# A change to a kernel

A Trainium2 kernel in raw Bass. Each change is traced through the code before it is run; then its result is given, and at the end why.

## The inputs

The reference program's inputs, by name, type and shape:

~~~text
L0_attn_x: float32 [8, 512, 128]
L0_attn_w_q: float32 [128, 1024]
L0_attn_w_kv: float32 [128, 2048]
L0_attn_w_out: float32 [1024, 128]
L0_attn_b_out: float32 [128]
L0_attn_sort_w: float32 [1, 12, 128, 64]
L0_ffn_attn_nw: float32 [128]
L0_ffn_attn_nb: float32 [128]
L0_ffn_wg: float32 [128, 8]
L0_ffn_inter_w: float32 [8, 128, 512]
L0_ffn_inter_b: float32 [8, 512]
L0_ffn_output_w: float32 [8, 512, 128]
L0_ffn_output_b: float32 [8, 128]
L0_ffn_res_inter_w: float32 [128, 512]
L0_ffn_res_inter_b: float32 [512]
L0_ffn_res_output_w: float32 [512, 128]
L0_ffn_res_output_b: float32 [128]
L0_ffn_res_coef: float32 [128, 2]
~~~

## The kernel

This version passes the check below. Parts that the changes do not touch are left out, as marked.

~~~python
from contextlib import ExitStack
import concourse.bass as bass
from concourse import mybir
F32 = mybir.dt.float32
BF16 = mybir.dt.bfloat16
I32 = mybir.dt.int32
ALU = mybir.AluOpType
ACT = mybir.ActivationFunctionType
AX_X = mybir.AxisListType.X
P = 128
TILES = 32
D = 128
DH = 64
HEADS = 16
LOCAL_HEADS = 4
SORT_HEADS = HEADS - LOCAL_HEADS
BUCKETS = 64
W = 8
SEQ = BUCKETS * W
TURNS = 4
TOK = 2 * SEQ
CHUNKS = 4
UNITS = 16
GROUPS = 8
WIN = 10 * W
WIDE = 12 * W
HALF = 32
HALF_WIDE = 9 * W
PAD = W + SEQ + 3 * W
EXPERTS = 8
CAP = 512
INTER = 512
ROW_RB1 = EXPERTS * INTER // P
ROW_NW = ROW_RB1 + INTER // P
ROW_NB = ROW_NW + 1
VEC = ROW_NB + 1
OUT_OF_SEQUENCE = -1.0e30
INVERSE_ROOT_SEED = 0x5F3759DF
PART = TILES // TURNS
ROW = D + 4
BLOCK = PART * ROW
def view(t, part, nparts, offset, dims):
    row = t.shape[1]
    return bass.AP(tensor=t, offset=part * row + offset, ap=[[row, nparts]] + dims)
def layer_norm_stats(nc, link, x, stats, small, n, eps, var_ready, wide=PART, at=0):
    for t in range(n):
        last = nc.vector.bn_stats(stats[:, 6 * t:6 * t + 6], x(t))
    link(last)
    st = stats[:, 0:6 * n].rearrange("p (t s) -> p s t", s=6)
    mean, _, a, b, v = (small[:, i * wide + at:i * wide + at + n] for i in range(5))
    nc.vector.tensor_tensor(a, st[:, 1, :], st[:, 4, :], ALU.add)
    nc.vector.tensor_tensor(b, st[:, 1, :], st[:, 4, :], ALU.subtract)
    link(nc.vector.tensor_tensor(v, st[:, 2, :], st[:, 5, :], ALU.add))
    nc.vector.tensor_scalar(mean, a, 0.5, None, ALU.mult)
    nc.vector.tensor_scalar(v, v, 1.0 / D, eps, ALU.mult, ALU.add)
    link(nc.vector.tensor_tensor(b, b, b, ALU.mult))
    nc.vector.scalar_tensor_tensor(v, b, 0.25, v, ALU.mult, ALU.add).then_inc(var_ready, 1)
def layer_norm_scale(nc, link, small, n, wide=PART):
    _, rstd, a, b, v = (small[:, i * wide:i * wide + n] for i in range(5))
    link(nc.vector.tensor_scalar(a.bitcast(I32), v.bitcast(I32), 1, None, ALU.logical_shift_right))
    link(nc.vector.tensor_scalar(rstd.bitcast(I32), a.bitcast(I32), -1, INVERSE_ROOT_SEED, ALU.mult, ALU.add))
    nc.vector.tensor_scalar(a, v, -0.5, None, ALU.mult)
    for _ in range(3):
        link(nc.vector.tensor_tensor(b, rstd, rstd, ALU.mult))
        link(nc.vector.tensor_tensor(b, b, a, ALU.mult))
        link(nc.vector.scalar_tensor_tensor(rstd, b, 1.5, rstd, ALU.add, ALU.mult))
def layer_norm_rows(nc, small, out, x, n, wide=PART):
    for t in range(n):
        last = nc.vector.tensor_scalar(out(t), x(t), small[:, t:t + 1], small[:, wide + t:wide + t + 1],
                                       ALU.subtract, ALU.mult)
    return last
EMPTIED_BY = {"xt": "act", "at": "act", "gates": "dve", "prefix": "dve", "feats": "act", "v": "act", "k": "act", "rt": "act", "q": "act", "kn": "act", "vr": "act",
              "logits": "dve", "kr": "dve", "out": "dve"}
NEXT_AFTER = {("softmax", 0): [("next norm", "stats")], ("softmax", 8): [("next norm", 0)], ("values", 8): [("next norm", 1)],
              ("softmax", 10): [("next bias",)]}
NORM_AFTER = {("softmax", 1): [("ffn norm", "x1")], ("softmax", 3): [("ffn norm", "scale y")],
# ... lines 77 to 84 left out
    def four(name, c):
        return [(name, c, n) for n in range(4)]
# ... lines 87 to 124 left out
def first_plan():
    four = range(4)
    return ([("v", 0, n) for n in four] + [("feats", g) for g in range(3)] + [("k", 0, n) for n in four] +
            [("logits", 0), ("logits", 1), ("R",)] + [("q", 0, n) for n in four])
class Banks:
    def __init__(self, steps, base, it=None, per_turn=None):
        self.order = [s for s in steps if s[0] in EMPTIED_BY]
        self.base, self.it, self.per_turn = base, it, per_turn
        self.count = {"full": 0, "act": 0, "dve": 0}
        self.nth = {}
        for job in self.order:
            who = EMPTIED_BY[job[0]]
            self.nth[job] = (self.count["full"], self.count[who])
            self.count["full"] += 1
            self.count[who] += 1
    def value(self, which, n):
        v = self.base[which] + n
        return v if self.it is None else self.it * self.per_turn[which] + v
    def total(self):
        return {k: self.base[k] + self.count[k] for k in self.base}
def dispatch_tensors(nc, A):
    if "disp" not in A:
        A["disp"] = nc.dram_tensor("disp", (EXPERTS * CAP + TOK, ROW), F32, kind="Internal").ap()
        A["moe"] = nc.dram_tensor("moe", (TILES * P + EXPERTS * CAP, D), F32, kind="Internal").ap()
        A["at"] = nc.dram_tensor("at", (TURNS, P, TOK), F32, kind="Internal").ap()
    return A["disp"], A["moe"], A["at"]
def residual_weights(x_sb):
    return x_sb[:, 0:INTER], x_sb[:, INTER:INTER + INTER // P * D]
class Gating:
    LINKS = 15
    def __init__(self, nc, ctx, tag, n):
        def sb(name, cols, dt=F32):
            return ctx.enter_context(nc.sbuf_tensor(f"{name}_{tag}", [P, cols], dt))
        E = EXPERTS
# ... lines 159 to 169 left out
    def bcast(self, col, k):
        return col.unsqueeze(2).to_broadcast([P, self.n, k])
    def make_constants(self, link):
        g, E, n = self.nc.gpsimd, EXPERTS, self.n
        g.memset(self.upper[:, :], 1.0)
        g.memset(self.ones[:, :], 1.0)
        g.memset(self.chosen_bf[:, :], 0.0)
        g.iota(self.slot_i[:, :], pattern=[[P, n]], base=E * CAP, channel_multiplier=1)
        g.iota(self.counts_i[:, 0:E], pattern=[[-1, E]], base=E, channel_multiplier=0)
        link(g.iota(self.counts_i[:, E:2 * E], pattern=[[CAP, E]], base=0, channel_multiplier=0))
        link(g.affine_select(out=self.upper[:, :], in_=self.upper[:, :], compare_op=ALU.is_gt, fill=0.0, base=0,
                             pattern=[[1, P]], channel_multiplier=-1))
        g.tensor_copy(self.spare[:, :], self.slot_i[:, :])
        g.tensor_copy(self.rank[:, :], self.counts_i[:, 0:E])
        g.tensor_copy(self.first_slot[:, :], self.counts_i[:, E:2 * E])
    def shift(self, link, logits):
        v, E, n = self.nc.vector, EXPERTS, self.n
        lg = logits[:, 0:n * (E + 2)].rearrange("p (t e) -> p t e", e=E + 2)
        v.tensor_reduce(self.gmax, lg[:, :, 0:E], AX_X, ALU.max)
        link(v.tensor_reduce(self.cmax, lg[:, :, E:E + 2], AX_X, ALU.max))
        v.tensor_tensor(self.gt[:, :, 0:E], lg[:, :, 0:E], self.bcast(self.gmax, E), ALU.subtract)
        return v.tensor_tensor(self.gt[:, :, E:E + 2], lg[:, :, E:E + 2], self.bcast(self.cmax, 2), ALU.subtract)
    def choose(self, link, live):
        v, E, n, gt = self.nc.vector, EXPERTS, self.n, self.gt
        rank = view(self.rank, 0, P, 0, [[0, n], [1, E]])
        w1 = self.work1[:, :].rearrange("p (t e) -> p t e", e=E)
        w2 = self.work2[:, :].rearrange("p (t e) -> p t e", e=E)
# ... lines 197 to 209 left out
    def prefix(self, bank):
        t, E, n = self.nc.tensor, EXPERTS, self.n
        t.matmul(bank[:, 0:(n + 1) * E], self.upper[:, :], self.chosen_bf[:, :], start=True, stop=False)
        for k in range(1, n + 1):
            last = t.matmul(bank[:, k * E:(n + 1) * E], self.ones[:, :], self.chosen_bf[:, 0:(n + 1 - k) * E],
                            start=False, stop=(k == n))
        return last
    def locate(self, link, bank, carry):
        v, E, n = self.nc.vector, EXPERTS, self.n
        w2 = self.work2[:, :].rearrange("p (t e) -> p t e", e=E)
        link(v.tensor_tensor(w2, bank[:, 0:n * E].rearrange("p (t e) -> p t e", e=E),
                             carry.unsqueeze(1).to_broadcast([P, n, E]), ALU.add))
        return v.tensor_tensor(carry, carry, bank[:, n * E:(n + 1) * E], ALU.add)
    def slots(self, link, share_out, c0_out):
        v, E, n, gt = self.nc.vector, EXPERTS, self.n, self.gt
        w1 = self.work1[:, :].rearrange("p (t e) -> p t e", e=E)
        w2 = self.work2[:, :].rearrange("p (t e) -> p t e", e=E)
# ... lines 227 to 238 left out
def attention_block(nc, ctx, x_sb, ident, vecs, w_gate, base_dram, A):
    def sb(name, cols, dt=F32):
        return ctx.enter_context(nc.sbuf_tensor(name, [P, cols], dt))
    def psum(name, cols):
        return ctx.enter_context(nc.psum_tensor(name, [P, cols], F32))
    def sem(name):
        return ctx.enter_context(nc.semaphore(name))
# ... lines 246 to 259 left out
    KEYS = 2 * TOK + 64
# ... lines 261 to 278 left out
    bn = sb("bn", 6 * PART)
    ln_small = sb("ln_small", 10 * PART)
# ... lines 281 to 283 left out
    G = Gating(nc, ctx, "a", PART)
# ... lines 285 to 288 left out
    WORK_BANKS = 3
# ... lines 290 to 292 left out
    ps_o = psum("ps_o", 512)
# ... lines 294 to 299 left out
    consts_ready = sem("consts_ready")
# ... lines 301 to 304 left out
    base_ready = sem("base_ready")
    rows_ready = sem("rows_ready")
# ... lines 307 to 318 left out
    var_ready = sem("var_ready")
# ... lines 320 to 348 left out
    o_full = sem("o_full")
    o_done = sem("o_done")
    xg = x_sb[:, :].rearrange("p (t r) -> p t r", r=ROW)[:, PART:, 0:D]
    WIDE_LN = 2 * PART
    yr = y_rows[:, :].rearrange("p (t r) -> p t r", r=ROW)
    def x_tiles(block, t, n):
        cols = x_sb[:, bass.ds(block * BLOCK + t * ROW, n * ROW)]
        return cols.rearrange("p (t r) -> p t r", r=ROW)[:, :, 0:D]
    FIRST, TURN, LAST = first_plan(), plan(range(CHUNKS), True), plan(range(CHUNKS), False)
# ... lines 358 to 360 left out
    def first_banks():
        return Banks(FIRST, before_first)
    def turn_banks(it):
        return Banks(TURN, before_turns, it, per_turn)
    def last_banks():
        return Banks(LAST, {k: before_turns[k] + (TURNS - 1) * per_turn[k] for k in per_turn})
    def own_keys(c, pp, cols):
        return view(keys, 0, P, (2 * KEYS if c % 2 else 0) + pp * TOK, cols)
    def own_first(c):
        return c % 2 == 0
    def mixed_keys(pp, cols):
        return view(keys, 0, P, KEYS + pp * TOK, cols)
    def spread(u):
        if u < 4:
            shape, src, m, n = (GROUPS, 4, 24), [[24, GROUPS], [0, 4], [1, 24]], (mask_loc, [[0, GROUPS], [24, 4], [1, 24]]), WIDE
        else:
            a = 2 * GROUPS
            shape, src, m, n = (a, W, W), [[W, a], [0, W], [1, W]], (mask_sort, [[0, a], [W, W], [1, W]]), P
        return nc.vector.tensor_tensor(p_wide[:, 0:GROUPS * n].rearrange("p (a m b) -> p a m b", m=shape[1], b=shape[2]),
                                       view(probs, 0, P, 0, src), view(m[0], 0, P, 0, m[1]), ALU.mult)
    def full(eng, banks, job):
        eng.wait_ge(work_full, banks.value("full", banks.nth[job][0] + 1))
    def emptied(eng, banks, job):
        who = EMPTIED_BY[job[0]]
        eng.wait_ge(work_act if who == "act" else work_dve, banks.value(who, banks.nth[job][1] + 1))
    def bank(banks, job):
        o = banks.nth[job][0] % WORK_BANKS * 512
        return work[:, o:o + 512]
# ... lines 389 to 392 left out
        def load_x(i):
            sp.dma_start(xg[:, PART * i:PART * (i + 1), :], xd[:, PART * i:PART * (i + 1), :]).then_inc(x_loaded[i], 16)
# ... lines 395 to 411 left out
        def local_values(banks):
            emptied(sp, banks, ("v", 0, 3))
            for b in range(2):
                for g in range(GROUPS):
                    lo = 1 if g == 0 else 0
                    hi = 9 if g == GROUPS - 1 else 10
                    src = BUCKETS * b + GROUPS * g - 1
                    sp.dma_start(view(vals[0], lo * W, (hi - lo) * W, (b * GROUPS + g) * 256, [[1, 256]]),
                                 view(v_nat, src + lo, hi - lo, 0, [[256, W], [1, 256]])).then_inc(loc_loaded, 16)
# ... lines 421 to 449 left out
        w1, w2 = residual_weights(x_sb)
# ... lines 451 to 461 left out
        def link(ins):
            done[0] += 1
            ins.then_inc(pool_chain, 1)
            pool.wait_ge(pool_chain, done[0])
# ... lines 466 to 505 left out
        def add_bias(block):
            xv = x_tiles(block, 0, PART)
            nc.gpsimd.tensor_tensor(xv, xv, view(bias_out, 0, P, 0, [[0, PART], [1, D]]), ALU.add).then_inc(x_biased, 1)
# ... lines 509 to 539 left out
        def transposed(n):
            act.wait_ge(xt_full, n + 1)
            src = work[:, n * 512:n * 512 + 512]
            nc.scalar.copy(xn_cur[:, n * 512:n * 512 + 512], src)
            nc.scalar.copy(view(xn_turned, 0, P, 64 * n, [[P, W], [1, 64]]), src.rearrange("p (u t) -> p t u", t=W)).then_inc(xt_done, 1)
        def turn(it, steps, banks):
            def empty(job, dst, src):
                full(act, banks, job)
                nc.scalar.copy(dst, src).then_inc(work_act, 1)
# ... lines 549 to 635 left out
    def _(dve):
        done = [0]
        def link(ins):
            done[0] += 1
            ins.then_inc(dve_chain, 1)
            dve.wait_ge(dve_chain, done[0])
        def normalise_first():
            dve.wait_ge(x_loaded[0], 16)
            layer_norm_stats(nc, link, lambda t: xg[:, t, :], bn, ln_small, PART, 1e-5, var_ready, WIDE_LN)
            dve.wait_ge(var_ready, 1)
            layer_norm_scale(nc, link, ln_small, PART, WIDE_LN)
            for half in range(2):
                t0 = 4 * half
                layer_norm_rows(nc, ln_small[:, 4 * half:], lambda t: xn_nat[:, (t0 + t) * D:(t0 + t + 1) * D],
                                lambda t: xg[:, t0 + t, :], 4, WIDE_LN).then_inc(xn_ready, 1)
            dve.wait_ge(xn_ready, 2)
        def bucket_sums():
            nc.vector.tensor_reduce(xsum_cur[:, :], xn_cur[:, :].rearrange("p (b w) -> p b w", w=W), AX_X,
                                    ALU.add).then_inc(xsum_ready, 1)
        def turn(it, steps, banks):
            rmax, rsum, rinv = (rstat[:, 16 * k:16 * k + SORT_HEADS] for k in range(3))
            hs = [(0, 8), (8, 12)]
            R_LINKS = 4
            NORM_LINKS = 2 * (3 + 11) + 3
            def rlink(k, ins):
                ins.then_inc(r_link, 1)
                dve.wait_ge(r_link, it * R_LINKS + (R_LINKS + k + 1))
# ... lines 663 to 683 left out
            def shifted_scores(u):
# ... lines 685 to 701 left out
                dve.wait_ge(s_done, it * UNITS + (u + 1))
                nc.vector.tensor_reduce(dst, src, AX_X, ALU.add).then_inc(picked, 1)
                dve.wait_ge(picked, it * UNITS + (u + 1))
                if u < 4:
                    nc.vector.tensor_tensor(sv, sv, edge[:, :], ALU.add).then_inc(edge_done, 1)
                    dve.wait_ge(edge_done, it * 4 + (u + 1))
                nc.vector.tensor_reduce(stat[:, 0:GROUPS], sv3, AX_X, ALU.max).then_inc(max_done, 1)
# ... lines 709 to 711 left out
            def probabilities(u):
                k = 24 if u < 4 else 16
                sv3 = shifted[:, 0:GROUPS * k].rearrange("p (g k) -> p g k", k=k)
                dve.wait_ge(exped, it * UNITS + (u + 1))
                nc.vector.tensor_reduce(stat[:, GROUPS:2 * GROUPS], sv3, AX_X, ALU.add).then_inc(sum_done, 1)
                dve.wait_ge(sum_done, it * UNITS + (u + 1))
                nc.vector.reciprocal(stat[:, 2 * GROUPS:3 * GROUPS], stat[:, GROUPS:2 * GROUPS]).then_inc(inv_done, 1)
# ... lines 719 to 726 left out
            def norm_link(ins):
                norm_links[0] += 1
                ins.then_inc(norm_chain, 1)
                dve.wait_ge(norm_chain, it * NORM_LINKS + norm_links[0])
            def ffn_norm(part):
                def x(t):
                    return x_sb[:, bass.ds(it * BLOCK + t * ROW, D)]
                def y(t):
                    return yr[:, t, 0:D]
# ... lines 736 to 740 left out
                elif part == "y":
                    dve.wait_ge(rows_free, it + 1)
                    layer_norm_rows(nc, ln_small, y, x, PART, WIDE_LN).then_inc(y_ready, 1)
                elif part == "of y":
                    dve.wait_ge(y_ready, it + 1)
# ... lines 746 to 749 left out
                else:
                    dve.wait_ge(base_ready, it + 1)
                    layer_norm_rows(nc, ln_small, y, y, PART, WIDE_LN).then_inc(rows_ready, 1)
            def next_norm(part):
                def x(t):
                    return x_sb[:, bass.ds((it + 2) * BLOCK + t * ROW, D)]
                if part == "stats":
                    layer_norm_stats(nc, norm_link, x, bn, ln_small, PART, 1e-5, next_var, WIDE_LN, PART)
                    dve.wait_ge(next_var, it + 1)
                else:
                    layer_norm_rows(nc, ln_small[:, PART + 4 * part:], lambda t: xn_nat[:, (4 * part + t) * D:(4 * part + t + 1) * D],
                                    lambda t: x(4 * part + t), 4, WIDE_LN).then_inc(xn_ready, 1)
            gate_links = [0]
            def gate_link(ins):
                gate_links[0] += 1
                ins.then_inc(gate_chain, 1)
                dve.wait_ge(gate_chain, it * Gating.LINKS + gate_links[0])
# ... lines 767 to 780 left out
            for step in steps:
# ... lines 782 to 804 left out
                elif step[0] == "out":
# ... lines 806 to 810 left out
                    nc.vector.tensor_tensor(xs, xs, bank(banks, step).rearrange("p (t d) -> p t d", d=D),
                                            ALU.add).then_inc(work_dve, 1)
        normalise_first()
        dve.wait_ge(xt_done, 2)
        bucket_sums()
        dve.wait_ge(consts_ready, 1)
        turn(-1, FIRST, first_banks())
        dve.wait_ge(consts_ready, 2)
        for i in range(1, TURNS):
            dve.wait_ge(x_loaded[i], 16)
# ... lines 821 to 824 left out
    def _(pe):
        def transposed(n):
            pe.wait_ge(xn_ready, n + 1)
            for t in range(4):
                T = 4 * n + t
                last = nc.tensor.transpose(work[:, T * P:T * P + P], xn_nat[:, T * D:T * D + D], ident[:, :])
            last.then_inc(xt_full, 1)
        def turn(it, steps, banks):
            def free_bank(job):
                n = banks.nth[job][0]
                if n >= WORK_BANKS:
                    emptied(pe, banks, banks.order[n - WORK_BANKS])
                elif n == 0 and steps is not FIRST:
                    pe.wait_ge(work_act, banks.value("act", 0))
                    pe.wait_ge(work_dve, banks.value("dve", 0))
                return bank(banks, job)
# ... lines 841 to 863 left out
            def to_keys(u):
                pe.wait_ge(p_spread, it * UNITS + (u + 1))
                if u:
                    pe.wait_ge(e_done, it * UNITS + u)
                n = WIDE if u < 4 else P
                for g in range(GROUPS):
                    last = nc.tensor.transpose(ps_e[0:n, g * P:g * P + P], p_wide[:, g * n:g * n + n], ident[:, :])
                last.then_inc(e_full, 1)
            def values(u):
# ... lines 873 to 879 left out
                if u:
                    pe.wait_ge(o_done, it * UNITS + u)
                n = P if c else WIN
                for g in range(GROUPS):
                    for j in range(2):
                        o = (b * GROUPS + g) * 256 + (2 * pp + j) * 64
                        p = p_t[u % 2][0:n, g * P:(g + 1) * P].rearrange("k (h j q) -> k j h q", h=2, j=2)
                        last = nc.tensor.matmul(ps_o[64 * j:64 * j + 64, g * 64:g * 64 + 64], vals[c % 2][0:n, o:o + 64],
                                                p[:, j], start=True, stop=True)
                last.then_inc(o_full, 1)
            for step in steps:
                kind = step[0]
# ... lines 892 to 908 left out
                elif kind == "at":
                    n = step[1]
                    if n == 0:
                        pe.wait_ge(rows_ready, it + 1)
                    w = free_bank(step)
                    for t in range(4):
# ... lines 915 to 926 left out
                elif kind == "xt":
# ... lines 928 to 930 left out
                    for t in range(4):
                        T = 4 * n + t
# ... lines 933 to 1000 left out
                elif kind == "out":
                    c, n = step[1:]
                    if n == 0:
                        pe.wait_ge(o_done, it * UNITS + (4 * c + 4))
                    w = free_bank(step)
                    for t in range(4):
# ... lines 1007 to 1019 left out
        pe.wait_ge(ffn_loaded, 96)
        pe.wait_ge(consts_ready, 2)
        with pe.Fori(0, TURNS - 1) as it:
            turn(it, TURN, turn_banks(it))
        turn(TURNS - 1, LAST, last_banks())
def feed_forward_block(nc, ctx, x_sb, ident, vecs, w_gate, base_dram, A, out):
    def sb(name, cols, dt=F32):
        return ctx.enter_context(nc.sbuf_tensor(name, [P, cols], dt))
    def psum(name, cols):
        return ctx.enter_context(nc.psum_tensor(name, [P, cols], F32))
    def sem(name):
        return ctx.enter_context(nc.semaphore(name))
    E = EXPERTS
    CH = INTER // P
    GRP = TILES // 4
    KNOWN = GRP - 2
    H_BANKS = CH
    PIECES = 8
    moe_sb = sb("moe_sb", TILES * D)
    y_rows = sb("y_rows_b", BLOCK)
    a_t = sb("a_t", TILES * P)
    res_w1, res_w2 = residual_weights(x_sb)
    w1 = [sb(f"w1_{i}", INTER) for i in range(2)]
    w2 = [sb(f"w2_{i}", CH * D) for i in range(2)]
    b2 = sb("b2", E * D)
    res_b2 = sb("res_b2", D)
    cols = sb("cols", VEC)
    bn = sb("bn_b", 6 * PART)
    ln_small = sb("ln_small_b", 5 * PART)
    c0 = sb("c0", TILES)
    sending = sb("sending", 1)
    G = Gating(nc, ctx, "b", PART)
    carry = x_sb[:, TOK:TOK + E]
    h_t = [sb(f"h_t{i}", CH * 512) for i in range(2)]
# ... lines 1054 to 1056 left out
    xe_t = [sb(f"xe_t{i}", CAP) for i in range(2)]
    eo = [sb(f"eo{i}", 512) for i in range(2)]
    disp, moe, at_dram = dispatch_tensors(nc, A)
    ps_t = psum("ps_t", 1024)
    ps_h = psum("ps_h", H_BANKS * 512)
    ps_o = psum("ps_o_b", 1024)
    ps_g, ps_l = ps_t[:, 0:512], ps_t[:, 512:1024]
    mlp_in = sem("mlp_in")
    b2_in = sem("b2_in")
    at_in = [sem(f"at_in{i}") for i in range(TURNS)]
    consts_ready = sem("consts_ready_b")
    eo_ready = sem("eo_ready")
    eo_link = sem("eo_link")
    pool_chain = sem("pool_chain_b")
    dve_chain = sem("dve_chain_b")
    var_ready = sem("var_ready_b")
    base_ready = sem("base_ready_b")
    ids_ready = sem("ids_ready_b")
    rows_ready = sem("rows_ready_b")
# ... lines 1076 to 1086 left out
    h_full = sem("h_full")
    h_done = sem("h_done")
    o_full = sem("o_full_b")
    o_done = sem("o_done_b")
# ... lines 1091 to 1095 left out
    xt_full = sem("xt_full_b")
    xt_done = sem("xt_done_b")
    sent = [sem(f"sent{i}") for i in range(2)]
    res_added = sem("res_added")
    moe_in = [sem(f"moe_in{i}") for i in range(PIECES)]
    fin = sem("fin")
    stored = sem("stored")
    rg = x_sb[:, :].rearrange("p (t r) -> p t r", r=ROW)[:, PART:, :]
    x1g = rg[:, TILES - PART:, 0:D]
    yr = y_rows[:, :].rearrange("p (t r) -> p t r", r=ROW)
    mg = moe_sb[:, :].rearrange("p (t d) -> p t d", d=D)
    c_b1, c_rb1, c_nw, c_nb = 0, ROW_RB1, ROW_NW, ROW_NB
    GELU = ACT.Gelu_apprx_tanh
    block = ctx.enter_context(nc.Block())
    @block.sync
    def _(sp):
        sp.dma_start(a_t[:, 0:512], at_dram[1, :, 0:512]).then_inc(at_in[0], 16)
        sp.dma_start(a_t[:, 512:TOK], at_dram[1, :, 512:TOK]).then_inc(at_in[1], 16)
        sp.dma_start(res_b2[:, :], A["res_output_b"].rearrange("(a d) -> a d", a=1).to_broadcast([P, D])).then_inc(mlp_in, 16)
        for i in range(1, TURNS - 1):
            sp.dma_start(a_t[:, i * TOK:(i + 1) * TOK], at_dram[i + 1]).then_inc(at_in[i + 1], 16)
        sp.dma_start(b2[:, :], A["output_b"].rearrange("(a e) d -> a (e d)", a=1).to_broadcast([P, E * D])).then_inc(b2_in, 16)
        def load_w1(e, i):
            sp.dma_start(w1[i][:, :], A["inter_w"][bass.ds(e, 1), :, :].rearrange("a p n -> (a p) n")).then_inc(w1_loaded[i], 16)
        def load_w2(e, i):
            sp.dma_start(w2[i][:, :].rearrange("p (c d) -> p c d", d=D),
                         A["output_w"][bass.ds(e, 1), :, :].rearrange("a (c p) d -> p (a c) d", p=P)).then_inc(w2_loaded[i], 16)
        for i in range(2):
            load_w1(i, i)
            load_w2(i, i)
        sp.wait_ge(scattered, 16 * PART)
        for e in range(E):
            sp.dma_start(xe_all[:, e * CAP // P * ROW:(e + 1) * CAP // P * ROW],
                         disp[e * CAP:(e + 1) * CAP, :].rearrange("(p j) r -> p (j r)", p=P)).then_inc(xe_loaded[e], 16)
        with sp.Fori(0, E // 2 - 1) as turn:
            for i in range(2):
                sp.wait_ge(h_full, turn * (2 * CH) + (GRP * CH + CH * (i + 1)))
                load_w1(turn * 2 + (2 + i), i)
                sp.wait_ge(o_full, turn * 4 + (2 * GRP + 2 + 2 * i))
                load_w2(turn * 2 + (2 + i), i)
        for i in range(2):
            sp.wait_ge(sent[i], 64 * (E // 2))
        t = TILES // PIECES
        for i in range(PIECES):
            sp.dma_start(mg[:, t * i:t * i + t, :],
                         moe[0:TILES * P, :].rearrange("(p t) d -> p t d", t=TILES)[:, t * i:t * i + t, :]).then_inc(moe_in[i], 16)
        for i in range(PIECES):
            sp.wait_ge(fin, i + 1)
            sp.dma_start(out.rearrange("b (t p) d -> p (b t) d", p=P)[:, t * i:t * i + t, :],
                         rg[:, t * i:t * i + t, 0:D]).then_inc(stored, 16)
        sp.wait_ge(stored, 16 * PIECES)
    @block.gpsimd
    def _(pool):
        done = [0]
        def link(ins):
            done[0] += 1
            ins.then_inc(pool_chain, 1)
            pool.wait_ge(pool_chain, done[0])
        nc.gpsimd.tensor_copy(yr[:, :, D:ROW].bitcast(I32), rg[:, TILES - PART:, D:ROW].bitcast(I32)).then_inc(ids_ready, 1)
        G.make_constants(link)
        nc.gpsimd.memset(sending[:, :], 0.0).then_inc(consts_ready, 1)
        pool.wait_ge(ids_ready, 1)
        pool.wait_ge(rows_ready, 1)
        pool.wait_ge(slots_ready, 1)
        for t in range(PART):
            nc.gpsimd.indirect_dma_start(out=disp[:, :], out_offset=bass.IndirectOffsetOnAxis(ap=G.slot_i[:, t:t + 1], axis=0),
                                         in_=yr[:, t, :], in_offset=None).then_inc(scattered, 16)
        for e in range(E):
            i = e % 2
            for j in range(4):
                if j % 2 == 0:
                    pool.wait_ge(eo_ready, 2 * e + j // 2 + 1)
                nc.gpsimd.indirect_dma_start(
                    out=moe[:, :],
                    out_offset=bass.IndirectOffsetOnAxis(ap=view(xe_all, 0, P, (4 * e + j) * ROW + D, [[1, 1]]).bitcast(I32), axis=0),
                    in_=eo[i][:, j * D:j * D + D], in_offset=None).then_inc(sent[i], 16)
    def gelu_steps(act, base, i, bias, chunks=range(CH)):
        for c in chunks:
            act.wait_ge(h_full, base + (c + 1))
            nc.scalar.activation(h_t[i][:, c * 512:c * 512 + 512], ps_h[:, c * 512:c * 512 + 512], GELU,
                                 bias=bias(c)).then_inc(h_done, 1)
    @block.scalar
    def _(act):
        act.sem_inc(h_done, H_BANKS)
        def res_gelu(g):
            gelu_steps(act, g * CH, g % 2, lambda c: cols[:, c_rb1 + c:c_rb1 + c + 1])
        act.wait_ge(vecs_full, 1)
        nc.scalar.copy(cols[:, :], ps_l[:, 0:VEC]).then_inc(vecs_done, 1)
        act.wait_ge(vecs_done, 1)
        res_gelu(0)
        res_gelu(1)
        res_gelu(2)
        for n in range(2):
            act.wait_ge(t_full, n + 1)
            g = KNOWN + n
            nc.scalar.activation(a_t[:, g * 512:g * 512 + 512], ps_t[:, n * 512:n * 512 + 512], ACT.Identity,
                                 scale=cols[:, c_nw:c_nw + 1], bias=cols[:, c_nb:c_nb + 1]).then_inc(t_done, 1)
        res_gelu(3)
        act.wait_ge(shift_ready, 1)
        nc.scalar.activation(G.gates[:, :], G.gates[:, :], ACT.Exp).then_inc(exp_ready, 1)
        for g in range(4, GRP):
            res_gelu(g)
        with act.Fori(0, E // 2) as turn:
            for i in range(2):
                act.wait_ge(xt_full, turn * 2 + (i + 1))
                nc.scalar.activation(xe_t[i][:, :], ps_t[:, i * 512:i * 512 + 512], ACT.Identity,
                                     scale=cols[:, c_nw:c_nw + 1], bias=cols[:, c_nb:c_nb + 1]).then_inc(xt_done, 1)
                gelu_steps(act, turn * (2 * CH) + (GRP * CH + CH * i), i,
                           lambda c: cols[:, bass.ds(turn * (2 * CH) + (i * CH + c), 1)])
    @block.vector
    def _(dve):
        done = [0]
        def link(ins):
            done[0] += 1
            ins.then_inc(dve_chain, 1)
            dve.wait_ge(dve_chain, done[0])
        dve.sem_inc(o_done, 1)
        def add_residual(g):
            i = g % 2
            rv = res[i][:, :].rearrange("p (t d) -> p t d", d=D)
            dve.wait_ge(o_full, 2 * g + 2)
            nc.vector.tensor_tensor(rv.rearrange("p (a t) d -> p a t d", a=2), view(ps_o, 0, P, 0, [[512, 2], [D, 2], [1, D]]),
                                    view(res_b2, 0, P, 0, [[0, 2], [0, 2], [1, D]]), ALU.add).then_inc(o_done, 1)
            dve.wait_ge(o_done, g + 2)
            nc.vector.tensor_tensor(rv, rv, c0[:, 4 * g:4 * g + 4].unsqueeze(2).to_broadcast([P, 4, D]),
                                    ALU.mult).then_inc(res_link, 1)
            dve.wait_ge(res_link, g + 1)
            xs = rg[:, 4 * g:4 * g + 4, 0:D]
            nc.vector.tensor_tensor(xs, xs, rv, ALU.add).then_inc(res_added, 1)
        def y(t):
            return yr[:, t, 0:D]
        layer_norm_stats(nc, link, lambda t: x1g[:, t, :], bn, ln_small, PART, 1e-5, var_ready)
        nc.vector.tensor_copy(c0[:, 0:TILES - PART], rg[:, 0:TILES - PART, D + 2])
        dve.wait_ge(var_ready, 1)
        layer_norm_scale(nc, link, ln_small, PART)
        link(layer_norm_rows(nc, ln_small, y, lambda t: x1g[:, t, :], PART))
        layer_norm_stats(nc, link, y, bn, ln_small, PART, 1e-12, var_ready)
        nc.vector.tensor_tensor(x1g, x1g, yr[:, :, 0:D], ALU.add).then_inc(base_ready, 1)
        dve.wait_ge(var_ready, 2)
        layer_norm_scale(nc, link, ln_small, PART)
        dve.wait_ge(base_ready, 1)
        layer_norm_rows(nc, ln_small, y, y, PART).then_inc(rows_ready, 1)
        dve.wait_ge(mlp_in, 16)
        dve.wait_ge(consts_ready, 1)
        dve.wait_ge(ids_ready, 1)
        add_residual(0)
        add_residual(1)
        add_residual(2)
        dve.wait_ge(g_full, 1)
        G.shift(link, ps_g).then_inc(shift_ready, 1)
        dve.wait_ge(exp_ready, 1)
        G.choose(link, 1.0).then_inc(chosen_ready, 1)
        dve.wait_ge(l_full, 1)
        link(G.locate(link, ps_l, carry))
        G.slots(link, yr[:, :, D + 1], c0[:, TILES - PART:]).then_inc(slots_ready, 1)
        def stage(e, i):
            src = xe_all[:, bass.ds(e * (CAP // P * ROW), CAP // P * ROW)].rearrange("p (j r) -> p j r", r=ROW)
            nc.vector.tensor_copy(xe[i][:, :].rearrange("p (j d) -> p j d", d=D), src[:, :, 0:D]).then_inc(xe_ready, 1)
        def finish_rows(turn, i):
            be = b2[:, bass.ds(turn * (2 * D) + i * D, D)].unsqueeze(1).to_broadcast([P, 2, D])
            cols_e = xe_all[:, bass.ds(turn * (2 * CAP // P * ROW) + i * (CAP // P * ROW), CAP // P * ROW)]
            for half in range(2):
                ev = eo[i][:, half * 256:half * 256 + 256].rearrange("p (t d) -> p t d", d=D)
                dve.wait_ge(o_full, turn * 4 + (2 * GRP + 2 * i + half + 1))
                ins = nc.vector.tensor_tensor(ev, ps_o[:, half * 512:half * 512 + 256].rearrange("p (t d) -> p t d", d=D), be, ALU.add)
                if half:
                    ins.then_inc(o_done, 1)
                    dve.wait_ge(o_done, turn * 2 + (GRP + i + 2))
                else:
                    ins.then_inc(eo_link, 1)
                    dve.wait_ge(eo_link, turn * 2 + (i + 1))
                share = cols_e.rearrange("p (j r) -> p j r", r=ROW)[:, 2 * half:2 * half + 2, D + 1:D + 2].to_broadcast([P, 2, D])
                nc.vector.tensor_tensor(ev, ev, share, ALU.mult).then_inc(eo_ready, 1)
        for g in range(3, GRP - 2):
            add_residual(g)
        for i in range(2):
            dve.wait_ge(xe_loaded[i], 16)
            stage(i, i)
            add_residual(GRP - 2 + i)
        for e in range(2, E):
            dve.wait_ge(xe_loaded[e], 16)
        def stage_after_next(turn, i):
            dve.wait_ge(xt_full, turn * 2 + (i + 1))
            stage(turn * 2 + (2 + i), i)
# ... lines 1280 to 1288 left out
        for i in range(2):
            dve.wait_ge(sent[i], 64 * (E // 2 - 1))
            finish_rows(E // 2 - 1, i)
        dve.wait_ge(res_added, GRP)
        t = TILES // PIECES
        for i in range(PIECES):
            dve.wait_ge(moe_in[i], 16)
            part = rg[:, t * i:t * i + t, 0:D]
            nc.vector.tensor_tensor(part, part, mg[:, t * i:t * i + t, :], ALU.add).then_inc(fin, 1)
    @block.tensor
    def _(pe):
        nc.tensor.transpose(ps_l[:, 0:VEC], vecs[0:VEC, :], ident[0:VEC, 0:VEC]).then_inc(vecs_full, 1)
        def inner(base, wa, moving):
            for c in range(CH):
                pe.wait_ge(h_done, base + (c + 1))
                nc.tensor.matmul(ps_h[:, c * 512:c * 512 + 512], wa[:, c * P:c * P + P], moving,
                                 start=True, stop=True).then_inc(h_full, 1)
        def outer(base, passes, i, wb):
            pe.wait_ge(h_done, base + (H_BANKS + CH))
            pe.wait_ge(o_done, passes + 1)
            for j in range(4):
                for c in range(CH):
                    o = j // 2 * 512 + j % 2 * D
                    last = nc.tensor.matmul(ps_o[:, o:o + D],
                                            h_t[i][:, c * 512 + j * P:c * 512 + j * P + P],
                                            wb[:, c * D:c * D + D], start=(c == 0), stop=(c == CH - 1))
                if j % 2:
                    last.then_inc(o_full, 1)
        def res_inner(g):
            if g < 2:
                pe.wait_ge(at_in[g], 16)
            elif g < KNOWN and g % 2 == 0:
                pe.wait_ge(at_in[g // 2 + 1], 16)
            if g == KNOWN:
                pe.wait_ge(t_done, 2)
            inner(g * CH, res_w1, a_t[:, g * 512:g * 512 + 512])
        def res_outer(g):
            outer(g * CH, g, g % 2, res_w2)
        def expert_inner(turn, i):
            pe.wait_ge(w1_loaded[i], turn * 16 + 16)
            pe.wait_ge(xt_done, turn * 2 + (i + 1))
            inner(turn * (2 * CH) + (GRP * CH + CH * i), w1[i], xe_t[i][:, :])
        def expert_columns(turn, i):
            pe.wait_ge(xe_ready, turn * 2 + (i + 1))
            for j in range(4):
                last = nc.tensor.transpose(ps_t[:, i * 512 + j * P:i * 512 + j * P + P], xe[i][:, j * D:j * D + D],
                                           ident[:, :])
            last.then_inc(xt_full, 1)
        def expert_outer(turn, i):
            pe.wait_ge(w2_loaded[i], turn * 16 + 16)
            outer(turn * (2 * CH) + (GRP * CH + CH * i), turn * 2 + (GRP + i), i, w2[i])
        res_inner(0)
        res_inner(1)
        res_outer(0)
        res_inner(2)
        res_outer(1)
        pe.wait_ge(rows_ready, 1)
        pe.wait_ge(vecs_done, 1)
        for n in range(2):
            for t in range(4):
                last = nc.tensor.transpose(ps_t[:, n * 512 + t * P:n * 512 + t * P + P], yr[:, 4 * n + t, 0:D], ident[:, :])
            last.then_inc(t_full, 1)
        res_outer(2)
        pe.wait_ge(t_done, 2)
        for t in range(PART):
            T = TILES - PART + t
            last = nc.tensor.matmul(ps_g[:, t * (E + 2):(t + 1) * (E + 2)], a_t[:, T * P:T * P + P], w_gate[:, :],
                                    start=True, stop=True)
        last.then_inc(g_full, 1)
        res_inner(3)
        res_inner(4)
        res_outer(3)
        pe.wait_ge(chosen_ready, 1)
        G.prefix(ps_l).then_inc(l_full, 1)
        for g in range(5, GRP):
            res_inner(g)
            res_outer(g - 1)
        expert_columns(0, 0)
        res_outer(GRP - 1)
        expert_inner(0, 0)
        expert_columns(0, 1)
        with pe.Fori(0, E // 2 - 1) as turn:
# ... lines 1371 to 1377 left out
        expert_inner(last_turn, 1)
        expert_outer(last_turn, 0)
        expert_outer(last_turn, 1)
_INS = ['x', 'w_q', 'w_kv', 'w_out', 'b_out', 'sort_w']
_FFN = ['attn_nw', 'attn_nb', 'wg', 'inter_w', 'inter_b', 'output_w', 'output_b', 'res_inter_w', 'res_inter_b',
        'res_output_w', 'res_output_b', 'res_coef']
def program(nc, A, out):
    with ExitStack() as outer:
        x_sb = outer.enter_context(nc.sbuf_tensor("x_sb", [P, (TURNS + 1) * BLOCK], F32))
        ident = outer.enter_context(nc.sbuf_tensor("ident", [P, P], F32))
        vecs = outer.enter_context(nc.sbuf_tensor("vecs", [P, D], F32))
        w_gate = outer.enter_context(nc.sbuf_tensor("w_gate", [P, EXPERTS + 2], F32))
        base_dram = nc.dram_tensor("base", (TURNS, P, PART * D), F32, kind="Internal").ap()
        with ExitStack() as ctx:
            attention_block(nc, ctx, x_sb, ident, vecs, w_gate, base_dram, A)
        with ExitStack() as ctx:
            feed_forward_block(nc, ctx, x_sb, ident, vecs, w_gate, base_dram, A, out)
def kernel(**inputs):
# ... lines 1396 to 1401 left out
    for prefix, names in (("L0_attn_", _INS), ("L0_ffn_", _FFN)):
        for name in names:
            a = _np.ascontiguousarray(inputs[prefix + name])
            arrays[f"in_{name}_dram"] = a
            args[name] = nc.dram_tensor(f"in_{name}_dram", a.shape, _mybir.dt.from_np(a.dtype), kind="ExternalInput").ap()
    out = nc.dram_tensor("out_0_dram", (8, SEQ, D), _mybir.dt.float32, kind="ExternalOutput").ap()
# ... lines 1408 to 1411 left out
~~~

## The check

Each version is built for the chip and then run in the instruction-level simulator with its race detector on. The run must end, and the outputs must be finite and agree with the reference within bounds. A version can fail by a data race, a semaphore race, a deadlock, NaN or inf, wrong values, a read of memory that it has not written, or a refusal by the build. The simulator fills memory that was never written with NaN and refuses most reads of bytes that still belong to an earlier tile. The race detector takes semaphore waits and drains, with what follows from them, as order. Queue order serves between TensorE's matmuls and transposes, except in the row-tile case below; on another engine it does not order a compute instruction's write after an earlier compute instruction's read, whatever the distance. It also counts as data races, when nothing orders them, two engines on one PSUM bank and 32-partition quadrant, reads included; two matmuls from different row tiles of one tiling mode into one bank and quadrant; and two Pool instructions in which different Q7 cores both read or both write the same 16 partitions, the cores being counted from each operand's start partition. A wait on an engine's compute instruction covers its earlier compute instructions. Most reads of SBUF or PSUM bytes last written under another tensor's name are refused, padding included.

## Change 1, to the kernel above

~~~diff
--- before.py
+++ after.py
@@ -1032,8 +1032,10 @@
     E = EXPERTS
     CH = INTER // P
     GRP = TILES // 4
+    AHEAD = 6
     KNOWN = GRP - 2
     H_BANKS = CH
+    O_BANKS = 2
     PIECES = 8
     moe_sb = sb("moe_sb", TILES * D)
     y_rows = sb("y_rows_b", BLOCK)
@@ -1047,7 +1049,6 @@
     bn = sb("bn_b", 6 * PART)
     ln_small = sb("ln_small_b", 5 * PART)
     c0 = sb("c0", TILES)
-    sending = sb("sending", 1)
     G = Gating(nc, ctx, "b", PART)
     carry = x_sb[:, TOK:TOK + E]
     h_t = [sb(f"h_t{i}", CH * 512) for i in range(2)]
@@ -1059,14 +1060,13 @@
     disp, moe, at_dram = dispatch_tensors(nc, A)
     ps_t = psum("ps_t", 1024)
     ps_h = psum("ps_h", H_BANKS * 512)
-    ps_o = psum("ps_o_b", 1024)
+    ps_o = psum("ps_o_b", O_BANKS * 512)
     ps_g, ps_l = ps_t[:, 0:512], ps_t[:, 512:1024]
     mlp_in = sem("mlp_in")
     b2_in = sem("b2_in")
     at_in = [sem(f"at_in{i}") for i in range(TURNS)]
     consts_ready = sem("consts_ready_b")
     eo_ready = sem("eo_ready")
-    eo_link = sem("eo_link")
     pool_chain = sem("pool_chain_b")
     dve_chain = sem("dve_chain_b")
     var_ready = sem("var_ready_b")
@@ -1096,8 +1096,9 @@
     xt_full = sem("xt_full_b")
     xt_done = sem("xt_done_b")
     sent = [sem(f"sent{i}") for i in range(2)]
+    moe_in = [sem(f"moe_in{i}") for i in range(PIECES)]
+    eo_link = sem("eo_link")
     res_added = sem("res_added")
-    moe_in = [sem(f"moe_in{i}") for i in range(PIECES)]
     fin = sem("fin")
     stored = sem("stored")
     rg = x_sb[:, :].rearrange("p (t r) -> p t r", r=ROW)[:, PART:, :]
@@ -1129,9 +1130,9 @@
                          disp[e * CAP:(e + 1) * CAP, :].rearrange("(p j) r -> p (j r)", p=P)).then_inc(xe_loaded[e], 16)
         with sp.Fori(0, E // 2 - 1) as turn:
             for i in range(2):
-                sp.wait_ge(h_full, turn * (2 * CH) + (GRP * CH + CH * (i + 1)))
+                sp.wait_ge(h_full, turn * (2 * CH) + (AHEAD * CH + CH * (i + 1)))
                 load_w1(turn * 2 + (2 + i), i)
-                sp.wait_ge(o_full, turn * 4 + (2 * GRP + 2 + 2 * i))
+                sp.wait_ge(o_full, turn * 4 + (2 * AHEAD + 2 + 2 * i))
                 load_w2(turn * 2 + (2 + i), i)
         for i in range(2):
             sp.wait_ge(sent[i], 64 * (E // 2))
@@ -1153,7 +1154,7 @@
             pool.wait_ge(pool_chain, done[0])
         nc.gpsimd.tensor_copy(yr[:, :, D:ROW].bitcast(I32), rg[:, TILES - PART:, D:ROW].bitcast(I32)).then_inc(ids_ready, 1)
         G.make_constants(link)
-        nc.gpsimd.memset(sending[:, :], 0.0).then_inc(consts_ready, 1)
+        nc.gpsimd.memset(moe_sb[:, 0:1], 0.0).then_inc(consts_ready, 1)
         pool.wait_ge(ids_ready, 1)
         pool.wait_ge(rows_ready, 1)
         pool.wait_ge(slots_ready, 1)
@@ -1177,31 +1178,34 @@
     @block.scalar
     def _(act):
         act.sem_inc(h_done, H_BANKS)
-        def res_gelu(g):
-            gelu_steps(act, g * CH, g % 2, lambda c: cols[:, c_rb1 + c:c_rb1 + c + 1])
+        def res_gelu(g, after=0, chunks=range(CH)):
+            gelu_steps(act, (after + g) * CH, g % 2, lambda c: cols[:, c_rb1 + c:c_rb1 + c + 1], chunks)
         act.wait_ge(vecs_full, 1)
         nc.scalar.copy(cols[:, :], ps_l[:, 0:VEC]).then_inc(vecs_done, 1)
         act.wait_ge(vecs_done, 1)
         res_gelu(0)
         res_gelu(1)
-        res_gelu(2)
+        res_gelu(2, chunks=range(2))
         for n in range(2):
             act.wait_ge(t_full, n + 1)
             g = KNOWN + n
             nc.scalar.activation(a_t[:, g * 512:g * 512 + 512], ps_t[:, n * 512:n * 512 + 512], ACT.Identity,
                                  scale=cols[:, c_nw:c_nw + 1], bias=cols[:, c_nb:c_nb + 1]).then_inc(t_done, 1)
-        res_gelu(3)
+        res_gelu(2, chunks=range(2, CH))
         act.wait_ge(shift_ready, 1)
         nc.scalar.activation(G.gates[:, :], G.gates[:, :], ACT.Exp).then_inc(exp_ready, 1)
-        for g in range(4, GRP):
+        res_gelu(3)
+        for g in range(4, AHEAD):
             res_gelu(g)
         with act.Fori(0, E // 2) as turn:
             for i in range(2):
                 act.wait_ge(xt_full, turn * 2 + (i + 1))
                 nc.scalar.activation(xe_t[i][:, :], ps_t[:, i * 512:i * 512 + 512], ACT.Identity,
                                      scale=cols[:, c_nw:c_nw + 1], bias=cols[:, c_nb:c_nb + 1]).then_inc(xt_done, 1)
-                gelu_steps(act, turn * (2 * CH) + (GRP * CH + CH * i), i,
+                gelu_steps(act, turn * (2 * CH) + (AHEAD * CH + CH * i), i,
                            lambda c: cols[:, bass.ds(turn * (2 * CH) + (i * CH + c), 1)])
+        for g in range(AHEAD, GRP):
+            res_gelu(g, E)
     @block.vector
     def _(dve):
         done = [0]
@@ -1209,14 +1213,15 @@
             done[0] += 1
             ins.then_inc(dve_chain, 1)
             dve.wait_ge(dve_chain, done[0])
-        dve.sem_inc(o_done, 1)
-        def add_residual(g):
+        dve.sem_inc(o_done, O_BANKS)
+        def add_residual(g, after=0):
             i = g % 2
+            n = after + g
             rv = res[i][:, :].rearrange("p (t d) -> p t d", d=D)
-            dve.wait_ge(o_full, 2 * g + 2)
-            nc.vector.tensor_tensor(rv.rearrange("p (a t) d -> p a t d", a=2), view(ps_o, 0, P, 0, [[512, 2], [D, 2], [1, D]]),
-                                    view(res_b2, 0, P, 0, [[0, 2], [0, 2], [1, D]]), ALU.add).then_inc(o_done, 1)
-            dve.wait_ge(o_done, g + 2)
+            dve.wait_ge(o_full, 2 * n + 2)
+            nc.vector.tensor_tensor(rv, ps_o[:, i * 512:i * 512 + 512].rearrange("p (t d) -> p t d", d=D),
+                                    view(res_b2, 0, P, 0, [[0, 4], [1, D]]), ALU.add).then_inc(o_done, 1)
+            dve.wait_ge(o_done, O_BANKS + n + 1)
             nc.vector.tensor_tensor(rv, rv, c0[:, 4 * g:4 * g + 4].unsqueeze(2).to_broadcast([P, 4, D]),
                                     ALU.mult).then_inc(res_link, 1)
             dve.wait_ge(res_link, g + 1)
@@ -1224,23 +1229,22 @@
             nc.vector.tensor_tensor(xs, xs, rv, ALU.add).then_inc(res_added, 1)
         def y(t):
             return yr[:, t, 0:D]
+        def first_y(t):
+            return moe_sb[:, t * D:t * D + D]
         layer_norm_stats(nc, link, lambda t: x1g[:, t, :], bn, ln_small, PART, 1e-5, var_ready)
         nc.vector.tensor_copy(c0[:, 0:TILES - PART], rg[:, 0:TILES - PART, D + 2])
         dve.wait_ge(var_ready, 1)
         layer_norm_scale(nc, link, ln_small, PART)
-        link(layer_norm_rows(nc, ln_small, y, lambda t: x1g[:, t, :], PART))
-        layer_norm_stats(nc, link, y, bn, ln_small, PART, 1e-12, var_ready)
-        nc.vector.tensor_tensor(x1g, x1g, yr[:, :, 0:D], ALU.add).then_inc(base_ready, 1)
+        link(layer_norm_rows(nc, ln_small, first_y, lambda t: x1g[:, t, :], PART))
+        layer_norm_stats(nc, link, first_y, bn, ln_small, PART, 1e-12, var_ready)
         dve.wait_ge(var_ready, 2)
         layer_norm_scale(nc, link, ln_small, PART)
-        dve.wait_ge(base_ready, 1)
-        layer_norm_rows(nc, ln_small, y, y, PART).then_inc(rows_ready, 1)
+        layer_norm_rows(nc, ln_small, y, first_y, PART).then_inc(rows_ready, 1)
+        nc.vector.tensor_tensor(x1g, x1g, mg[:, 0:PART, :], ALU.add).then_inc(base_ready, 1)
         dve.wait_ge(mlp_in, 16)
         dve.wait_ge(consts_ready, 1)
         dve.wait_ge(ids_ready, 1)
         add_residual(0)
-        add_residual(1)
-        add_residual(2)
         dve.wait_ge(g_full, 1)
         G.shift(link, ps_g).then_inc(shift_ready, 1)
         dve.wait_ge(exp_ready, 1)
@@ -1256,22 +1260,22 @@
             cols_e = xe_all[:, bass.ds(turn * (2 * CAP // P * ROW) + i * (CAP // P * ROW), CAP // P * ROW)]
             for half in range(2):
                 ev = eo[i][:, half * 256:half * 256 + 256].rearrange("p (t d) -> p t d", d=D)
-                dve.wait_ge(o_full, turn * 4 + (2 * GRP + 2 * i + half + 1))
+                dve.wait_ge(o_full, turn * 4 + (2 * AHEAD + 2 * i + half + 1))
                 ins = nc.vector.tensor_tensor(ev, ps_o[:, half * 512:half * 512 + 256].rearrange("p (t d) -> p t d", d=D), be, ALU.add)
                 if half:
                     ins.then_inc(o_done, 1)
-                    dve.wait_ge(o_done, turn * 2 + (GRP + i + 2))
+                    dve.wait_ge(o_done, turn * 2 + (O_BANKS + AHEAD + i + 1))
                 else:
                     ins.then_inc(eo_link, 1)
                     dve.wait_ge(eo_link, turn * 2 + (i + 1))
                 share = cols_e.rearrange("p (j r) -> p j r", r=ROW)[:, 2 * half:2 * half + 2, D + 1:D + 2].to_broadcast([P, 2, D])
                 nc.vector.tensor_tensor(ev, ev, share, ALU.mult).then_inc(eo_ready, 1)
-        for g in range(3, GRP - 2):
+        for g in range(1, AHEAD - 2):
             add_residual(g)
         for i in range(2):
             dve.wait_ge(xe_loaded[i], 16)
             stage(i, i)
-            add_residual(GRP - 2 + i)
+            add_residual(AHEAD - 2 + i)
         for e in range(2, E):
             dve.wait_ge(xe_loaded[e], 16)
         def stage_after_next(turn, i):
@@ -1289,6 +1293,8 @@
         for i in range(2):
             dve.wait_ge(sent[i], 64 * (E // 2 - 1))
             finish_rows(E // 2 - 1, i)
+        for g in range(AHEAD, GRP):
+            add_residual(g, E)
         dve.wait_ge(res_added, GRP)
         t = TILES // PIECES
         for i in range(PIECES):
@@ -1298,36 +1304,35 @@
     @block.tensor
     def _(pe):
         nc.tensor.transpose(ps_l[:, 0:VEC], vecs[0:VEC, :], ident[0:VEC, 0:VEC]).then_inc(vecs_full, 1)
-        def inner(base, wa, moving):
-            for c in range(CH):
+        def inner(base, wa, moving, chunks=range(CH)):
+            for c in chunks:
                 pe.wait_ge(h_done, base + (c + 1))
                 nc.tensor.matmul(ps_h[:, c * 512:c * 512 + 512], wa[:, c * P:c * P + P], moving,
                                  start=True, stop=True).then_inc(h_full, 1)
-        def outer(base, passes, i, wb):
+        def outer(base, emptied, i, wb, columns):
             pe.wait_ge(h_done, base + (H_BANKS + CH))
-            pe.wait_ge(o_done, passes + 1)
+            pe.wait_ge(o_done, emptied + O_BANKS)
             for j in range(4):
                 for c in range(CH):
-                    o = j // 2 * 512 + j % 2 * D
-                    last = nc.tensor.matmul(ps_o[:, o:o + D],
+                    last = nc.tensor.matmul(ps_o[:, columns(j):columns(j) + D],
                                             h_t[i][:, c * 512 + j * P:c * 512 + j * P + P],
                                             wb[:, c * D:c * D + D], start=(c == 0), stop=(c == CH - 1))
                 if j % 2:
                     last.then_inc(o_full, 1)
-        def res_inner(g):
+        def res_inner(g, after=0, chunks=range(CH)):
             if g < 2:
                 pe.wait_ge(at_in[g], 16)
             elif g < KNOWN and g % 2 == 0:
                 pe.wait_ge(at_in[g // 2 + 1], 16)
             if g == KNOWN:
                 pe.wait_ge(t_done, 2)
-            inner(g * CH, res_w1, a_t[:, g * 512:g * 512 + 512])
-        def res_outer(g):
-            outer(g * CH, g, g % 2, res_w2)
+            inner((after + g) * CH, res_w1, a_t[:, g * 512:g * 512 + 512], chunks)
+        def res_outer(g, after=0):
+            outer((after + g) * CH, AHEAD + E if after else g - 1, g % 2, res_w2, lambda j: g % 2 * 512 + j * D)
         def expert_inner(turn, i):
             pe.wait_ge(w1_loaded[i], turn * 16 + 16)
             pe.wait_ge(xt_done, turn * 2 + (i + 1))
-            inner(turn * (2 * CH) + (GRP * CH + CH * i), w1[i], xe_t[i][:, :])
+            inner(turn * (2 * CH) + (AHEAD * CH + CH * i), w1[i], xe_t[i][:, :])
         def expert_columns(turn, i):
             pe.wait_ge(xe_ready, turn * 2 + (i + 1))
             for j in range(4):
@@ -1336,35 +1341,35 @@
             last.then_inc(xt_full, 1)
         def expert_outer(turn, i):
             pe.wait_ge(w2_loaded[i], turn * 16 + 16)
-            outer(turn * (2 * CH) + (GRP * CH + CH * i), turn * 2 + (GRP + i), i, w2[i])
+            outer(turn * (2 * CH) + (AHEAD * CH + CH * i), turn * 2 + (AHEAD + i), i, w2[i], lambda j: j // 2 * 512 + j % 2 * D)
         res_inner(0)
         res_inner(1)
         res_outer(0)
-        res_inner(2)
-        res_outer(1)
+        res_inner(2, chunks=range(2))
         pe.wait_ge(rows_ready, 1)
         pe.wait_ge(vecs_done, 1)
         for n in range(2):
             for t in range(4):
                 last = nc.tensor.transpose(ps_t[:, n * 512 + t * P:n * 512 + t * P + P], yr[:, 4 * n + t, 0:D], ident[:, :])
             last.then_inc(t_full, 1)
-        res_outer(2)
+        res_inner(2, chunks=range(2, CH))
         pe.wait_ge(t_done, 2)
         for t in range(PART):
             T = TILES - PART + t
             last = nc.tensor.matmul(ps_g[:, t * (E + 2):(t + 1) * (E + 2)], a_t[:, T * P:T * P + P], w_gate[:, :],
                                     start=True, stop=True)
         last.then_inc(g_full, 1)
-        res_inner(3)
-        res_inner(4)
-        res_outer(3)
+        res_outer(1)
+        res_inner(3, chunks=range(2))
         pe.wait_ge(chosen_ready, 1)
         G.prefix(ps_l).then_inc(l_full, 1)
-        for g in range(5, GRP):
+        res_inner(3, chunks=range(2, CH))
+        res_outer(2)
+        for g in range(4, AHEAD):
             res_inner(g)
             res_outer(g - 1)
         expert_columns(0, 0)
-        res_outer(GRP - 1)
+        res_outer(AHEAD - 1)
         expert_inner(0, 0)
         expert_columns(0, 1)
         with pe.Fori(0, E // 2 - 1) as turn:
@@ -1378,6 +1383,10 @@
         expert_inner(last_turn, 1)
         expert_outer(last_turn, 0)
         expert_outer(last_turn, 1)
+        res_inner(AHEAD, E)
+        res_inner(AHEAD + 1, E)
+        res_outer(AHEAD, E)
+        res_outer(AHEAD + 1, E)
 _INS = ['x', 'w_q', 'w_kv', 'w_out', 'b_out', 'sort_w']
 _FFN = ['attn_nw', 'attn_nb', 'wg', 'inter_w', 'inter_b', 'output_w', 'output_b', 'res_inter_w', 'res_inter_b',
         'res_output_w', 'res_output_b', 'res_coef']
~~~

### Trace

1. The diff, in order.
- `AHEAD = 6` and `O_BANKS = 2` are new constants. The SBUF column `sending` is removed. `ps_o` is still 1024 columns.
- The declarations of `eo_link` and `moe_in` move.
- SP: the w1/w2 reload thresholds use AHEAD in place of GRP.
- Pool: the memset that increments `consts_ready` now targets `moe_sb[:, 0:1]`.
- ACT: gelu 2 is split, gelu 3 comes after the Exp, and gelus 6 and 7 come after the experts.
- DVE: `o_done` is seeded with 2. `add_residual` reads one bank, `g % 2`, and gains `after`. The first normalised rows go to `moe_sb` through `first_y`. The base add moves after `rows_ready`. Residuals are reordered, with 6 and 7 last.
- PE: `inner` takes chunks and `outer` takes a count and a column function. Groups are reordered, with 6 and 7 last.

2. SP reloads. `turn * (2 * CH) + (AHEAD * CH + CH * (i + 1))` gives 28 and 32 at turn 0, and 44 and 48 at turn 2. Six residual inners supply 24 of `h_full`, so 28 means expert 0's inner is finished. For w2, `2 * AHEAD + 2 + 2 * i` gives 14 and 16, and six outers supply 12. The counts agree.

3. Does the h pipeline keep its order? ACT runs gelus 0, 1, 2 (two chunks), the `a_t` copies, the rest of 2, Exp, 3, 4, 5, experts 0 to 7, then 6 and 7. PE runs its inners in that same group order.
- Group 2 has base 8. Its inner waits `h_done` 9 to 12, which with the seed of 4 means gelus 5 to 8, the previous users of those banks.
- Expert 0 has base 24.
- Group 6 has base (8+6)*4 = 56 and waits 57 to 60, so gelus 53 to 56. Group 7 waits 61 to 64.

For `h_t`, gelu 2 overwrites what outer 0 read. Its `h_full` wait is met by an inner issued after outer 0, and matmuls complete in program order. Gelu 3 follows an inner after outer 1, gelu 4 one after outer 2, gelu 5 one after outer 3. Gelus 6 and 7 follow both last expert outers. This closes.

4. Is `ps_o` guarded? `res_outer(g)` waits `o_done >= g - 1 + 2`.
- g=0 needs 1 and g=1 needs 2; the seed meets both.
- g=2 needs 3, so residual 0 has emptied bank 0. g=5 needs 6, so residual 3 has emptied bank 1.
- Expert 0 needs 6+2 = 8, so all six are emptied. Expert 7 needs 3*2+7+2 = 15.
- Groups 6 and 7 each need 14+2 = 16, so every expert is emptied, and they use banks 0 and 1 respectively.

`add_residual(6, E)` has n=14 and waits `o_full` 30, where 28 come from earlier outers. Its `o_done` wait is 17 and its `res_link` wait 7, following six earlier increments. `finish_rows` waits 9 for expert 0, which is 2+6+1. Four groups in one bank each start with `start=(c == 0)`, but one after another. A later clear removes bits and not data, as the Trainium skill's PSUM page states, so finished sums survive.

5. Can the new order deadlock? PE's two chunks of inner 2 precede the `rows_ready` wait, and ACT needs exactly two before its `t_full` wait. PE then issues the other two, which ACT consumes after `t_done`.
- `g_full` needs `t_done` 2. Outer 1 needs `h_done` 12, gelu count 8.
- Inner 3's first chunks need 13 and 14, gelu counts 9 and 10. `chosen_ready` needs residual 0, shift and Exp, none behind the prefix.
- Outer 2 needs gelu count 12 and residual 0. Outer 3 needs residual 1, which DVE runs after `slots`.
- `expert_columns(0, 0)` needs stage 0, after residual 3. Outer 5 needs only residual 3.

No cycle shows. The loop bodies at 1280-1288 and 1371-1377 are left out; nothing is assumed about them.

6. Are the gating banks safe? `ps_g` is written after `t_done` 2, past ACT's reads. The prefix writes `ps_l` after `chosen_ready`, and `vecs_done` was already waited for. This closes.

7. New operands. `first_y` is `[P, 128]` float32 in SBUF, legal for `tensor_scalar`, and `bn_stats` reads it after `link(layer_norm_rows(...))`. The last rows pass reads `first_y` and writes `yr`. `mg[:, 0:PART, :]` covers columns 0 to 1023 of `moe_sb`, exactly the eight tiles written, under the same name. The base add no longer has a wait on `base_ready`, but its later readers on DVE follow many completion waits. Is the final DMA into `mg` ordered after that add? SP waits for `sent`, which follows `slots_ready`, from a DVE instruction after the add. That closes.

8. Who else writes `moe_sb` early? Pool now runs `nc.gpsimd.memset(moe_sb[:, 0:1], 0.0).then_inc(consts_ready, 1)`, writing column 0 of all 128 partitions. DVE's `first_y(0)` is `moe_sb[:, 0:128]`, which contains that column. Does anything order the two writes?

DVE's waits before its write are the `link` waits on `dve_chain` and `dve.wait_ge(var_ready, 1)`, both incremented by DVE itself. `dve.wait_ge(consts_ready, 1)` and `dve.wait_ge(ids_ready, 1)` come only after the rows, the second norm and the base add. In the other direction, Pool's waits before the memset are on `pool_chain` alone; `pool.wait_ge(rows_ready, 1)` comes after it. So there is no edge either way between Pool's write and DVE's write, nor between Pool's write and DVE's `bn_stats`, second rows pass or base add over column 0.

9. Could the start of the block order them? Both instructions are in the same `nc.Block()`, on different engines' streams, so an entry barrier would precede both. The removed `sending` column had no other user in the printed lines, so the old target had no such partner. Were the memset to land after `first_y`, column 0 of tile 0 would become zero and values would change too. That depends on timing, while the missing order does not.

10. Residual buffers. `res[0]` is rewritten by residual 2 after residual 0 read it. The wait on `o_done` or `res_link` inside residual 1 is met by a later DVE instruction and covers that read. Residuals 6 and 7 are covered likewise.

11. Weighing. The counts, bank rotation and queue order close. The unordered pair is Pool's memset of `moe_sb[:, 0:1]` against DVE's first rows into `moe_sb[:, 0:128]`. It exists on every schedule and sits at the start of the block, before any damaged value could reach an output. Wrong values are possible but come second. The forecast is a data race.

Verdict before the run: it fails with a data race (chance of passing: 4 in 100).

### Result

The version failed with a data race.

~~~text
RaceCondition: Single-core race (core 0)
WRITE(moe_sb) without proper synchronization with prior op WRITE(moe_sb) which is Pool instruction #130, but this WRITE is only synchronized with Pool instructions through #118.
Prior Instruction I-5665 :  PL Memset out=[dt.float32@moe_sb_set:[[4096, 128], [1, 1]]] mode=Const constant=0  update:S[consts_ready_b]++1
Current Instruction I-6024 : DVE TensorScalarPtr wait:S[dve_chain_b]>=14 out=[dt.float32@moe_sb_set:[[4096, 128], [1, 128]]] in=[dt.float32@x_sb_set+4224:[[5280, 128], [1, 128]], dt.float32@ln_small_b_set:[[40, 128], [1, 1]], dt.float32@ln_small_b_set+8:[[40, 128], [1, 1]]] op0=AluOpType.subtract reverse0=False op1=AluOpType.mult reverse1=False apply_transpose=False is_tensor_scalar_addr=False is_scalar_tensor_tensor=False is_tensor_tensor_scan=False negate_second_output=False 
~~~

## Trying a fix

Step 8 found it: Pool #130 is the memset that increments `consts_ready_b`, and I-6024 is `first_y(0)` on `moe_sb`. The repair must give the memset bytes outside the `first_y` columns 0 to 1023; column 1024 stays idle until the final load.

~~~diff
--- before.py
+++ after.py
@@ -1155,5 +1155,5 @@
         nc.gpsimd.tensor_copy(yr[:, :, D:ROW].bitcast(I32), rg[:, TILES - PART:, D:ROW].bitcast(I32)).then_inc(ids_ready, 1)
         G.make_constants(link)
-        nc.gpsimd.memset(moe_sb[:, 0:1], 0.0).then_inc(consts_ready, 1)
+        nc.gpsimd.memset(moe_sb[:, PART * D:PART * D + 1], 0.0).then_inc(consts_ready, 1)
         pool.wait_ge(ids_ready, 1)
         pool.wait_ge(rows_ready, 1)
~~~

The memset now writes column 1024, while DVE's early rows and base add stop at 1023. The load of piece 2 overwrites that column later: DVE waits for `consts_ready` before `slots_ready`, Pool scatters after that, and SP waits for `sent`. Counts and SBUF total stay the same. The first race may have hidden another fault, with the omitted loop bodies the main uncertainty; the printed counts close, so a pass is likely. Chance of passing: 88 in 100.

The patched version passed the check.

The pass confirms that the pair was the fault; the patched version was not run on a chip. The patch cures it: Pool and DVE no longer write the same column, and no wait is added. It gives up nothing of the change, since the removed column `sending` stays removed. Bringing `sending` back would also serve, at the price of that column. The try's "must" is too strong: a DVE wait on `consts_ready` before the first rows would also order the pair, with the memset left on column 0. The omitted loop bodies passed with the rest.

## Why change 1 failed

The check's own rule decides: semaphore waits and drains, with what follows from them, give order. Before the change no order was needed, because the memset wrote `sending`, which no other printed line uses, and the first rows went to `yr`.

The Trainium skill's overview calls unsynchronised concurrent access a real hazard. A memset landing between DVE's write and its reads would zero live data (chip not run).

The trace in hindsight. Step 8 decided it.

Step 5, "nothing is assumed about them", is false: step 3's order of the expert inners and step 4's 28 earlier `o_full` increments rest on the left-out lines 1371-1377.

Step 5, "Outer 5 needs only residual 3", is false: it also waits for `h_done` 20 + 8 = 28, that is 24 gelus.

Step 9, "values would change too", is too wide: a memset landing after the base add harms nothing, since the load of `mg` overwrites that column later.

The patched version settles the counts, bank rotation and order under the check, including the loop bodies that step 5 left open. Step 9 assumed an entry barrier without a printed line. The wrong values it named would come from the same pair, which the patched version no longer has.

To carry over. When a dummy write that only carries a semaphore increment is moved into a live buffer, list every other access to those columns, DMAs included, and find the wait or drain that orders each, directly or through what follows from it. Here the wait on `consts_ready` came after the new DVE uses of column 0.
